# Norm reduction moved to split float32r matmuls, value accumulators spread over three PSUM banks, and the per-unit schedule retimed

A Trainium2 kernel in raw Bass, reviewed for correctness before it was run.

## The reference

~~~python
import numpy as np
import jax
import jax.numpy as jnp
def _softmax(x, axis=-1):
    return jax.nn.softmax(x, axis=axis)
def _gelu(x):
    return jax.nn.gelu(x, approximate=True)
def _silu(x):
    return jax.nn.silu(x)
def _sigmoid(x):
    return jax.nn.sigmoid(x)
def _layernorm(x, axis=-1, eps=1e-05):
    m = jnp.mean(x, axis=axis, keepdims=True)
    v = jnp.var(x, axis=axis, keepdims=True)
    return (x - m) / jnp.sqrt(v + eps)
def _scatter_add(tgt, idx, src, axis=0):
    return tgt.at[idx].add(src)
def _segment_sum(src, seg, n):
    return jax.ops.segment_sum(src, seg, n)
kernel_name = 'mk_adj_resnorm_d1_adj_r2_e441b4'
def setup_inputs(seed: int=0):
    np.random.seed(seed)
    _w = jnp.asarray
    def _rec_inputs():
        import jax
        import jax.numpy as jnp
        _gk = jax.random.key(seed)
        x = 7.22e-05 + 1 * jax.random.normal(jax.random.fold_in(_gk, 1), (8, 1024, 256), jnp.float32)
        _a = jax.random.bernoulli(jax.random.fold_in(_gk, 2), 0.0078125, (1024, 1024))
        _a = jnp.logical_or(_a, jnp.swapaxes(_a, -1, -2))
        _a = jnp.logical_or(_a, jnp.eye(1024, dtype=bool))
        _af = _a.astype(jnp.float32)
        adj = _af
        return (x, adj)
    x, adj = _rec_inputs()
    def _L0_gnn_setup():
        import jax, jax.numpy as jnp
        import numpy as np
        B, N, D = (8, 1024, 256)
        key = jax.random.key(seed)
        k1, k2, k3, k4, k5 = jax.random.split(key, 5)
        neuron_states = jax.random.normal(k1, (B, N, D), dtype=jnp.float32)
        adjacency = jax.random.randint(k2, (N, N), 0, 2).astype(jnp.float32)
        scale = 1.0 / np.sqrt(D)
        Wq = jax.random.normal(k3, (D, D), dtype=jnp.float32) * scale
        Wk = jax.random.normal(k4, (D, D), dtype=jnp.float32) * scale
        Wv = jax.random.normal(k5, (D, D), dtype=jnp.float32) * scale
        return {'neuron_states': neuron_states, 'adjacency': adjacency, 'Wq': Wq, 'Wk': Wk, 'Wv': Wv}
    _L0_gnn_all = _L0_gnn_setup()
    _L0_gnn_in = {k: v for k, v in _L0_gnn_all.items() if k in ('Wq', 'Wk', 'Wv')}
    del _L0_gnn_all
    return {'x': x, 'adj': adj, 'L0_gnn_Wq': _L0_gnn_in['Wq'], 'L0_gnn_Wk': _L0_gnn_in['Wk'], 'L0_gnn_Wv': _L0_gnn_in['Wv']}
def reference(x, adj, L0_gnn_Wq, L0_gnn_Wk, L0_gnn_Wv):
    import jax
    import jax.numpy as jnp
    def _L0_gnn_ref(neuron_states, adjacency, Wq, Wk, Wv):
        import jax, jax.numpy as jnp
        import numpy as np
        B, N, D = (8, 1024, 256)
        q = jnp.einsum('bnd,ed->bne', neuron_states, Wq)
        k = jnp.einsum('bnd,ed->bne', neuron_states, Wk)
        v = jnp.einsum('bnd,ed->bne', neuron_states, Wv)
        rel = jnp.einsum('bnd,bmd->bnm', q, k)
        rel = adjacency.T[None, :, :] * rel
        rel = rel / jnp.linalg.norm(rel, axis=2, keepdims=True)
        return jnp.einsum('bnm,bmd->bnd', rel, v)
    x = _layernorm(x + _L0_gnn_ref(x, adj, L0_gnn_Wq, L0_gnn_Wk, L0_gnn_Wv), axis=-1)
    return x
_drawn_inputs = setup_inputs
def setup_inputs(seed=0):
    import zlib
    import numpy as np
    out = dict(_drawn_inputs(seed))
    spreads = {}
    factors = {}
    for name, (base, spread) in spreads.items():
        noise = np.random.default_rng([zlib.crc32(name.encode()), seed]).standard_normal(out[name].shape)
        drawn = base * np.exp(spread * noise) if base else spread * noise
        out[name] = jnp.asarray(drawn.astype(out[name].dtype))
    for name, factor in factors.items():
        out[name] = (out[name] * factor).astype(out[name].dtype)
    return out
~~~

## The kernel before

This version passed the check below.

~~~python
import numpy as np
import concourse.bass as bass
from concourse import mybir
from contextlib import ExitStack
F32 = mybir.dt.float32
F32R = mybir.dt.float32r
ALU = mybir.AluOpType
ACT = mybir.ActivationFunctionType
B, N, D = 8, 1024, 256
P = 128
KT = D // P
MT = N // P
HALF = N // 2
NT = HALF // P
UNITS = 2 * B
RING = 4
PH = 4
UT = PH + MT
ADDS = MT - 1
EPS = 1e-5
PEEL = 2
BODY = 4
TRIPS = (UNITS - PEEL - 2) // BODY
assert PEEL + BODY * TRIPS == UNITS - 2 and UT % RING == 0
def run_units(eng, unit):
    for u in range(PEEL):
        unit(u, u)
    with eng.Fori(0, TRIPS) as i:
        for s in range(BODY):
            unit(i * BODY + (PEEL + s), (PEEL + s) % BODY)
    for u in range(UNITS - 2, UNITS):
        unit(u, u % BODY)
def build(nc, x, xT, adj, wq, wk, wvT, out):
    ctx = ExitStack()
    with ctx:
        def sb(name, shape, dt=F32):
            return ctx.enter_context(nc.sbuf_tensor(name, shape, dt))
        def bank(name):
            return ctx.enter_context(nc.psum_tensor(name, [P, 512], F32))
        def sem(name):
            return ctx.enter_context(nc.semaphore(name))
        adj_sb = sb("adj_sb", [P, MT, N])
        xt_raw = sb("xt_raw", [P, KT, N])
        xt_hi = [sb(f"xt_hi{i}", [P, KT, N], F32R) for i in range(2)]
        xt_lo = [sb(f"xt_lo{i}", [P, KT, N], F32R) for i in range(2)]
        y_hi = sb("y_hi", [P, KT, N], F32R)
        y_lo = sb("y_lo", [P, KT, N], F32R)
        v_hl = sb("v_hl", [P, MT, 2, D], F32R)
        rel_hi = [sb(f"rel_hi{h}", [P, MT, HALF], F32R) for h in range(2)]
        rel_lo = [sb(f"rel_lo{h}", [P, MT, HALF], F32R) for h in range(2)]
        sq = [sb(f"sq{i}", [P, HALF]) for i in range(2)]
        sqsum = [sb(f"sqsum{h}", [P, HALF]) for h in range(2)]
        xo = [sb(f"xo{h}", [P, NT, D]) for h in range(2)]
        wq_sb = sb("wq_sb", [P, KT, D])
        wk_sb = sb("wk_sb", [P, KT, D])
        wv_raw = sb("wv_raw", [P, KT, D])
        wv_hl = sb("wv_hl", [P, KT, 2, D], F32R)
        g_hi = sb("g_hi", [P, KT, D], F32R)
        g_lo = sb("g_lo", [P, KT, D], F32R)
        ones = sb("ones", [P, 1])
        minus_half = sb("minus_half", [P, NT])
        normsq = [sb(f"normsq{h}", [P, NT]) for h in range(2)]
        rnorm = [sb(f"rnorm{h}", [P, NT]) for h in range(2)]
        stats = [sb(f"stats{i}", [P, 6]) for i in range(2)]
        meanvar = sb("meanvar", [P, NT, 2])
        var_eps = sb("var_eps", [P, NT])
        rstd = [sb(f"rstd{h}", [P, NT]) for h in range(2)]
        shift = [sb(f"shift{h}", [P, NT]) for h in range(2)]
        ring = [bank(f"ring{i}") for i in range(RING)]
        pv = [bank(f"pv{i}") for i in range(2)]
        norm_ps = bank("norm_ps")
        g_ps = bank("g_ps")
        wqk_in = sem("wqk_in")
        wv_in = sem("wv_in")
        adj_in = [sem(f"adj_in{m}") for m in range(MT)]
        xt_in = sem("xt_in")
        x_in = [sem(f"x_in{h}") for h in range(2)]
        stored = [sem(f"stored{h}") for h in range(2)]
        g_done = sem("g_done")
        g_hi_done = sem("g_hi_done")
        g_lo_done = sem("g_lo_done")
        wv_hi_done = sem("wv_hi_done")
        wv_lo_done = sem("wv_lo_done")
        ones_done = sem("ones_done")
        xt_hi_done = sem("xt_hi_done")
        xt0_lo_done = sem("xt0_lo_done")
        xt_lo_done = sem("xt_lo_done")
        tile_full = sem("tile_full")
        masked = sem("masked")
        hi_done = sem("hi_done")
        lo_done = sem("lo_done")
        squared = sem("squared")
        added = sem("added")
        norm_full = sem("norm_full")
        normsq_done = sem("normsq_done")
        rnorm_done = sem("rnorm_done")
        pv_full = sem("pv_full")
        x_added = sem("x_added")
        pv_free = sem("pv_free")
        stats_done = sem("stats_done")
        aggr_done = sem("aggr_done")
        var_done = sem("var_done")
        rstd_done = sem("rstd_done")
        shift_done = sem("shift_done")
        normalised = sem("normalised")
        def batch_rows(t, u, k):
            return t[bass.ds(u * HALF, HALF), :].rearrange("(t p) d -> p t d", p=P)
        x_rows = x.rearrange("b n d -> (b n) d")
        out_rows = out.rearrange("b n d -> (b n) d")
        xT_rows = xT.rearrange("b d n -> (b d) n")
        def half_of(t, h):
            return slice(h * HALF, (h + 1) * HALF)
        def piece(t, i):
            return t[:, i % KT, (i // KT) * HALF:(i // KT + 1) * HALF]
        block = ctx.enter_context(nc.Block())
        @block.sync
        def _(sp):
            def load_xt(b):
                sp.dma_start(xt_raw[:, :, :],
                             xT_rows[bass.ds(b * D, D), :].rearrange("(k p) n -> p k n", p=P)).then_inc(xt_in, 16)
            def load_x(u, k):
                sp.dma_start(xo[k % 2][:, :, :], batch_rows(x_rows, u, k)).then_inc(x_in[k % 2], 16)
            def store(u, k):
                sp.dma_start(batch_rows(out_rows, u, k), xo[k % 2][:, :, :]).then_inc(stored[k % 2], 16)
            sp.dma_start(wq_sb[:, :, :], wq.rearrange("(k p) d -> p k d", p=P)).then_inc(wqk_in, 16)
            sp.dma_start(wk_sb[:, :, :], wk.rearrange("(k p) d -> p k d", p=P)).then_inc(wqk_in, 16)
            load_xt(0)
            for m in range(MT):
                sp.dma_start(adj_sb[:, m, :], adj[m * P:(m + 1) * P, :]).then_inc(adj_in[m], 16)
                if m == 1:
                    sp.dma_start(wv_raw[:, :, :], wvT.rearrange("(k p) d -> p k d", p=P)).then_inc(wv_in, 16)
            def unit(u, k):
                if k % 2 == 0 and not (isinstance(u, int) and u == UNITS - 2):
                    if isinstance(u, int) and u == 0:
                        sp.wait_ge(xt_hi_done, PH)
                        sp.wait_ge(xt0_lo_done, PH)
                    else:
                        sp.wait_ge(xt_hi_done, u * (PH // 2) + PH)
                        sp.wait_ge(xt_lo_done, u * (PH // 2))
                    if isinstance(u, int):
                        load_xt(u // 2 + 1)
                    else:
                        sp.dma_start(xt_raw[:, :, :],
                                     xT_rows[bass.ds(u * (D // 2) + D, D), :].rearrange(
                                         "(k p) n -> p k n", p=P)).then_inc(xt_in, 16)
                if not (isinstance(u, int) and u < 2):
                    sp.wait_ge(normalised, u * NT - NT)
                    store(u - 2, k)
                    if k % 2 == 0:
                        sp.wait_ge(stored[0], u * 8)
                    else:
                        sp.wait_ge(stored[1], u * 8 - 8)
                load_x(u, k)
            run_units(sp, unit)
            sp.wait_ge(normalised, (UNITS - 1) * NT)
            store(UNITS - 2, 0)
            for n in range(NT):
                sp.wait_ge(normalised, (UNITS - 1) * NT + n + 1)
                r0 = (UNITS - 1) * HALF + n * P
                sp.dma_start(out_rows[r0:r0 + P, :], xo[1][:, n, :]).then_inc(stored[1], 16)
            sp.wait_ge(stored[0], 16 * B)
            sp.wait_ge(stored[1], 16 * (B - 1) + 16 * NT)
        @block.tensor
        def _(pe):
            def mm(o, l, r, start, stop):
                return nc.tensor.matmul(o, l, r, start=start, stop=stop)
            pe.wait_ge(wqk_in, 32)
            for dt in range(KT):
                for e in range(KT):
                    last = mm(g_ps[:, dt * D:(dt + 1) * D], wq_sb[:, e, dt * P:(dt + 1) * P], wk_sb[:, e, :],
                              e == 0, e == KT - 1)
            last.then_inc(g_done, 1)
            def project_y(u, k):
                xh, xl = xt_hi[k // 2], xt_lo[k // 2]
                if isinstance(u, int) and u == 0:
                    pe.wait_ge(g_hi_done, 1)
                    pe.wait_ge(g_lo_done, 1)
                for i in range(PH):
                    if isinstance(u, int) and u == 0:
                        if i % KT == 0:
                            pe.wait_ge(xt_hi_done, i + KT)
                            pe.wait_ge(xt0_lo_done, i + KT)
                    else:
                        if i == 0:
                            pe.wait_ge(xt_hi_done, u * (PH // 2) + PH)
                            pe.wait_ge(xt_lo_done, u * (PH // 2))
                        free_rel(u - 1, MT - PH + i)
                    c, e = i // KT, i % KT
                    n_ = slice(c * HALF, (c + 1) * HALF)
                    e_ = slice(e * P, (e + 1) * P)
                    for d in range(KT):
                        mm(ring[i][:, :], g_hi[:, d, e_], xh[:, d, n_], d == 0, False)
                        mm(ring[i][:, :], g_hi[:, d, e_], xl[:, d, n_], False, False)
                        last = mm(ring[i][:, :], g_lo[:, d, e_], xh[:, d, n_], False, d == KT - 1)
                    last.then_inc(tile_full, 1)
            def project_v(u, k):
                xh, xl = xt_hi[k // 2], xt_lo[k // 2]
                if isinstance(u, int) and u == 1:
                    pe.wait_ge(wv_hi_done, 1)
                    pe.wait_ge(wv_lo_done, 1)
                for i in range(PH):
                    free_rel(u - 1, MT - PH + i)
                    for s in range(2):
                        m_ = slice((2 * i + s) * P, (2 * i + s + 1) * P)
                        o = ring[i][:, s * D:(s + 1) * D]
                        for d in range(KT):
                            mm(o, xh[:, d, m_], wv_hl[:, d, 0, :], d == 0, False)
                            mm(o, xh[:, d, m_], wv_hl[:, d, 1, :], False, False)
                            last = mm(o, xl[:, d, m_], wv_hl[:, d, 0, :], False, d == KT - 1)
                    last.then_inc(tile_full, 1)
            def free_rel(u, j):
                pe.wait_ge(lo_done, u * UT + (PH + j + 1))
            def scores(u, k, j):
                if j == 0:
                    pe.wait_ge(lo_done, u * UT + KT)
                elif j < PH:
                    pe.wait_ge(lo_done, u * UT + (j + 1))
                else:
                    free_rel(u, j - PH)
                xh, xl = xt_hi[k // 2], xt_lo[k // 2]
                n_ = slice((k % 2) * HALF, (k % 2 + 1) * HALF)
                m_ = slice(j * P, (j + 1) * P)
                o = ring[j % RING][:, :]
                for d in range(KT):
                    mm(o, xh[:, d, m_], y_hi[:, d, n_], d == 0, False)
                    mm(o, xh[:, d, m_], y_lo[:, d, n_], False, False)
                    last = mm(o, xl[:, d, m_], y_hi[:, d, n_], False, d == KT - 1)
                last.then_inc(tile_full, 1)
            def rel_v(u, k, j):
                n, c, h = j // 2, j % 2, (k - 1) % 2
                if j == 0:
                    pe.wait_ge(lo_done, u * UT + PH if k % 2 else u * UT)
                if c == 0 and not (isinstance(u, int) and u == 1 and n < 2):
                    pe.wait_ge(pv_free, u * NT + (n - NT - 1))
                o = pv[n % 2]
                n_ = slice(n * P, (n + 1) * P)
                for m in range(c * MT // 2, (c + 1) * MT // 2):
                    hi = (o[:, :], rel_hi[h][:, m, n_], v_hl[:, m, :, :].rearrange("p a d -> p (a d)"))
                    lo = (o[:, 0:D], rel_lo[h][:, m, n_], v_hl[:, m, 0, :])
                    if m < MT - 1:
                        mm(*hi, m == 0, False)
                        mm(*lo, False, False)
                    else:
                        mm(*lo, False, False)
                        mm(*hi, False, True).then_inc(pv_full, 1)
            def norms(u, k):
                h = (k - 1) % 2
                pe.wait_ge(added, u * ADDS)
                if isinstance(u, int) and u == 1:
                    pe.wait_ge(ones_done, 1)
                if not (isinstance(u, int) and u < 2):
                    pe.wait_ge(normsq_done, u - 1)
                for n in range(NT):
                    last = mm(norm_ps[:, n:n + 1], sqsum[h][:, n * P:(n + 1) * P], ones[:, :],
                              True, True)
                last.then_inc(norm_full, 1)
            def unit(u, k):
                (project_v if k % 2 else project_y)(u, k)
                first = isinstance(u, int) and u == 0
                for j in range(MT):
                    scores(u, k, j)
                    if first or j == 0:
                        continue
                    if j == 2:
                        norms(u, k)
                    rel_v(u, k, j - 1)
                if not first:
                    rel_v(u, k, MT - 1)
            run_units(pe, unit)
            for j in range(MT):
                if j == 1:
                    norms(UNITS, 0)
                rel_v(UNITS, 0, j)
        @block.scalar
        def _(act):
            def to_hi(dst, src):
                return nc.scalar.activation(dst, src, ACT.Copy)
            act.wait_ge(xt_in, 16)
            for i in range(PH):
                to_hi(piece(xt_hi[0], i), piece(xt_raw, i)).then_inc(xt_hi_done, 1)
            act.wait_ge(g_done, 1)
            to_hi(g_hi[:, :, :].rearrange("p k d -> p (k d)"), g_ps[:, :]).then_inc(g_hi_done, 1)
            act.wait_ge(wv_in, 16)
            to_hi(wv_hl[:, :, 0, :], wv_raw[:, :, :]).then_inc(wv_hi_done, 1)
            def normalise(u, k, n, count):
                act.wait_ge(shift_done, count)
                t = xo[k % 2][:, n, :]
                nc.scalar.activation(t, t, ACT.Identity, bias=shift[k % 2][:, n:n + 1],
                                     scale=rstd[k % 2][:, n:n + 1]).then_inc(normalised, 1)
            def unit(u, k):
                h = k % 2
                for i in range(PH):
                    act.wait_ge(tile_full, u * UT + (i + 1))
                    if h:
                        dst = v_hl[:, 2 * i:2 * i + 2, 0, :]
                        src = ring[i][:, :].rearrange("p (s d) -> p s d", s=2)
                    else:
                        dst, src = piece(y_hi, i), ring[i][:, :]
                    to_hi(dst, src).then_inc(hi_done, 1)
                for j in range(MT):
                    act.wait_ge(masked, u * MT + (j + 1))
                    to_hi(rel_hi[h][:, j, :], ring[j % RING][:, :]).then_inc(hi_done, 1)
                    if j == 0:
                        dst = sqsum[h]
                        if not (isinstance(u, int) and u < 2):
                            act.wait_ge(norm_full, u - 1)
                    else:
                        g = (ADDS * h + j - 1) % 2
                        dst = sq[g]
                        if not (isinstance(u, int) and u == 0 and j < 3):
                            act.wait_ge(added, u * ADDS + (j - 2))
                    nc.scalar.activation(dst[:, :], ring[j % RING][:, :], ACT.Square).then_inc(squared, 1)
                    if j >= 5 and not (isinstance(u, int) and u < 2):
                        for n in ((0,), (1,), (2, 3))[j - 5]:
                            normalise(u - 2, k, n, u - 1)
                    if h and j % 2 == 0 and not (isinstance(u, int) and u == UNITS - 1):
                        i = j // 2
                        if i == 0:
                            act.wait_ge(xt_in, u * 8 + 24)
                        to_hi(piece(xt_hi[(k // 2 + 1) % 2], i), piece(xt_raw, i)).then_inc(xt_hi_done, 1)
            run_units(act, unit)
            for n in range(NT):
                normalise(UNITS - 2, 0, n, UNITS - 1)
            for n in range(NT):
                normalise(UNITS - 1, 1, n, UNITS + n)
        @block.gpsimd
        def _(pool):
            nc.gpsimd.memset(ones[:, :], 1.0).then_inc(ones_done, 1)
            nc.gpsimd.memset(minus_half[:, :], -0.5).then_inc(ones_done, 1)
            pool.wait_ge(ones_done, 2)
            def inverse_norm(w, kw):
                h = kw % 2
                pool.wait_ge(normsq_done, w + 1)
                nc.gpsimd.tensor_tensor(rnorm[h][:, :], normsq[h][:, :], minus_half[:, :],
                                        ALU.pow).then_inc(rnorm_done, 1)
            def inverse_deviation(w, kw, n0, n1, count):
                pool.wait_ge(var_done, count)
                nc.gpsimd.tensor_tensor(rstd[kw % 2][:, n0:n1], var_eps[:, n0:n1], minus_half[:, n0:n1],
                                        ALU.pow).then_inc(rstd_done, 1)
            def unit(u, k):
                h = k % 2
                for j in range(1, MT):
                    pool.wait_ge(squared, u * MT + (j + 1))
                    if not (isinstance(u, int) and u == 0 and j == 1):
                        pool.wait_ge(added, u * ADDS + (j - 1))
                    g = (ADDS * h + j - 1) % 2
                    nc.gpsimd.tensor_tensor(sqsum[h][:, :], sqsum[h][:, :], sq[g][:, :], ALU.add).then_inc(added, 1)
                    if j == 3 and not (isinstance(u, int) and u == 0):
                        inverse_norm(u - 1, (k - 1) % BODY)
                        if not (isinstance(u, int) and u == 1):
                            inverse_deviation(u - 2, (k - 2) % BODY, 0, NT, u - 1)
                    if h and j % 2 == 1 and not (isinstance(u, int) and u == UNITS - 1):
                        i = j // 2
                        nb = (k // 2 + 1) % 2
                        pool.wait_ge(xt_hi_done, u * 2 + (PH - 2 + i + 1))
                        nc.gpsimd.tensor_tensor(piece(xt_lo[nb], i), piece(xt_raw, i),
                                                piece(xt_hi[nb], i).bitcast(F32),
                                                ALU.subtract).then_inc(xt_lo_done, 1)
            run_units(pool, unit)
            inverse_deviation(UNITS - 2, 0, 0, NT, UNITS - 1)
            inverse_norm(UNITS - 1, 1)
            for n in range(NT):
                inverse_deviation(UNITS - 1, 1, n, n + 1, UNITS + n)
        @block.vector
        def _(dve):
            def to_lo(dst, src, hi):
                return nc.vector.tensor_tensor(dst, src, hi.bitcast(F32), ALU.subtract)
            for i in range(PH):
                dve.wait_ge(xt_hi_done, i + 1)
                to_lo(piece(xt_lo[0], i), piece(xt_raw, i), piece(xt_hi[0], i)).then_inc(xt0_lo_done, 1)
            dve.wait_ge(g_hi_done, 1)
            to_lo(g_lo[:, :, :].rearrange("p k d -> p (k d)"), g_ps[:, :],
                  g_hi[:, :, :].rearrange("p k d -> p (k d)")).then_inc(g_lo_done, 1)
            dve.wait_ge(wv_hi_done, 1)
            to_lo(wv_hl[:, :, 1, :], wv_raw[:, :, :], wv_hl[:, :, 0, :]).then_inc(wv_lo_done, 1)
            def mask(u, k, j):
                if isinstance(u, int) and u == 0:
                    dve.wait_ge(adj_in[j], 16)
                dve.wait_ge(tile_full, u * UT + (PH + j + 1))
                t = ring[j % RING][:, :]
                nc.vector.tensor_tensor(t, t, adj_sb[:, j, (k % 2) * HALF:(k % 2 + 1) * HALF],
                                        ALU.mult).then_inc(masked, 1)
            def phase_lo(u, k, i):
                dve.wait_ge(hi_done, u * UT + (i + 1))
                if k % 2:
                    v = v_hl[:, 2 * i:2 * i + 2, :, :]
                    ins = to_lo(v[:, :, 1, :], ring[i][:, :].rearrange("p (s d) -> p s d", s=2), v[:, :, 0, :])
                else:
                    ins = to_lo(piece(y_lo, i), ring[i][:, :], piece(y_hi, i))
                ins.then_inc(lo_done, 1)
            def rel_split(u, k, j):
                dve.wait_ge(squared, u * MT + (j + 1))
                h = k % 2
                to_lo(rel_lo[h][:, j, :], ring[j % RING][:, :], rel_hi[h][:, j, :]).then_inc(lo_done, 1)
            def norm_squares(w, kw):
                h = kw % 2
                dve.wait_ge(norm_full, w + 1)
                nc.vector.tensor_copy(normsq[h][:, :], norm_ps[:, 0:NT]).then_inc(normsq_done, 1)
            def add_x(w, kw, n):
                h = kw % 2
                dve.wait_ge(pv_full, w * NT + (n + 1))
                if n == 0:
                    dve.wait_ge(rnorm_done, w + 1)
                    dve.wait_ge(x_in[h], w * 8 + (8 if h else 16))
                t = xo[h][:, n, :]
                nc.vector.scalar_tensor_tensor(t, pv[n % 2][:, 0:D], rnorm[h][:, n:n + 1], t,
                                               ALU.mult, ALU.add).then_inc(x_added, 1)
            def add_cross(w, kw, n):
                h = kw % 2
                dve.wait_ge(x_added, w * NT + (n + 1))
                t = xo[h][:, n, :]
                nc.vector.scalar_tensor_tensor(t, pv[n % 2][:, D:2 * D], rnorm[h][:, n:n + 1], t,
                                               ALU.mult, ALU.add).then_inc(pv_free, 1)
            def tile_stats(w, kw, n):
                dve.wait_ge(pv_free, w * NT + (n + 1))
                nc.vector.bn_stats(stats[n % 2][:, :], xo[kw % 2][:, n, :]).then_inc(stats_done, 1)
            def tile_aggr(w, kw, n):
                nc.vector.bn_aggr(meanvar[:, n, :], stats[n % 2][:, :]).then_inc(aggr_done, 1)
            def variance(w, n0, n1):
                dve.wait_ge(aggr_done, w * NT + n1)
                nc.vector.tensor_scalar_add(var_eps[:, n0:n1], meanvar[:, n0:n1, 1], EPS).then_inc(var_done, 1)
            def shift_of(w, kw, n0, n1, count):
                h = kw % 2
                dve.wait_ge(rstd_done, count)
                nc.vector.scalar_tensor_tensor(shift[h][:, n0:n1], meanvar[:, n0:n1, 0], -1.0, rstd[h][:, n0:n1],
                                               ALU.mult, ALU.mult).then_inc(shift_done, 1)
            def unit(u, k):
                one = isinstance(u, int) and u == 0
                two = isinstance(u, int) and u == 1
                p, kp = u - 1, (k - 1) % BODY
                q, kq = u - 2, (k - 2) % BODY
                has_p, has_q = not one, not (one or two)
                for i in range(PH):
                    phase_lo(u, k, i)
                    if has_q:
                        if i == 0:
                            add_x(q, kq, 2)
                        elif i == 1:
                            add_cross(q, kq, 2)
                        elif i == 2:
                            tile_stats(q, kq, 2)
                if has_q:
                    dve.wait_ge(stats_done, q * NT + 3)
                mask(u, k, 0)
                if has_q:
                    tile_aggr(q, kq, 2)
                    add_x(q, kq, 3)
                mask(u, k, 1)
                if has_q:
                    add_cross(q, kq, 3)
                rel_split(u, k, 0)
                mask(u, k, 2)
                if has_q:
                    tile_stats(q, kq, 3)
                    dve.wait_ge(stats_done, q * NT + 4)
                rel_split(u, k, 1)
                if has_q:
                    tile_aggr(q, kq, 3)
                mask(u, k, 3)
                if has_p:
                    norm_squares(p, kp)
                if has_q:
                    variance(q, 0, NT)
                rel_split(u, k, 2)
                for j in range(4, MT):
                    n = (j - 4) // 2
                    mask(u, k, j)
                    if has_p:
                        if j % 2 == 0:
                            add_x(p, kp, n)
                        else:
                            tile_stats(p, kp, n)
                            dve.wait_ge(stats_done, p * NT + (n + 1))
                    rel_split(u, k, j - 1)
                    if has_q and j == 4:
                        shift_of(q, kq, 0, NT, q + 1)
                    if has_p:
                        if j % 2 == 0:
                            add_cross(p, kp, n)
                        else:
                            tile_aggr(p, kp, n)
                rel_split(u, k, MT - 1)
            run_units(dve, unit)
            q, kq = UNITS - 2, (UNITS - 2) % BODY
            for n in (2, 3):
                add_x(q, kq, n)
                add_cross(q, kq, n)
                tile_stats(q, kq, n)
                dve.wait_ge(stats_done, q * NT + n + 1)
                tile_aggr(q, kq, n)
            variance(q, 0, NT)
            shift_of(q, kq, 0, NT, q + 1)
            p, kp = UNITS - 1, (UNITS - 1) % BODY
            norm_squares(p, kp)
            for n in range(NT):
                add_x(p, kp, n)
                add_cross(p, kp, n)
                tile_stats(p, kp, n)
                dve.wait_ge(stats_done, p * NT + n + 1)
                tile_aggr(p, kp, n)
                variance(p, n, n + 1)
                shift_of(p, kp, n, n + 1, p + n + 1)
def kernel(x, adj, L0_gnn_Wq, L0_gnn_Wk, L0_gnn_Wv):
    import concourse.bacc as bacc
    from concourse.bass_utils import run_bass_kernel_spmd
    nc = bacc.Bacc("TRN2", target_bir_lowering=False, num_devices=1)
    x = np.ascontiguousarray(x)
    arrays = {
        "x": x,
        "xT": np.ascontiguousarray(x.transpose(0, 2, 1)),
        "adj": np.ascontiguousarray(adj),
        "wq": np.ascontiguousarray(L0_gnn_Wq),
        "wk": np.ascontiguousarray(L0_gnn_Wk),
        "wvT": np.ascontiguousarray(np.asarray(L0_gnn_Wv).T),
    }
    args = [nc.dram_tensor(name, a.shape, F32, kind="ExternalInput").ap() for name, a in arrays.items()]
    out = nc.dram_tensor("out", x.shape, F32, kind="ExternalOutput").ap()
    build(nc, *args, out)
    r = run_bass_kernel_spmd(nc, [arrays], core_ids=[0])
    return r.results[0]["out"]
~~~

## The change

The change replaces the fp32 column-sum matmuls of the row norms by float32r ones, splitting the sum of squares into a rounded high part (ScalarE) and a remainder (GpSimd) that accumulate against a two-column vector of ones. The G product and the norms now share one PSUM bank, and the freed bank gives the relation-times-value product three accumulators, so that TensorE waits less for VectorE. The norms, their inverse and the split of the next batch's `xT` move earlier in each unit, so that the scale is ready before the first output tile needs it.

~~~diff
--- before.py
+++ after.py
@@ -48,17 +48,19 @@
         v_hl = sb("v_hl", [P, MT, 2, D], F32R)
         rel_hi = [sb(f"rel_hi{h}", [P, MT, HALF], F32R) for h in range(2)]
         rel_lo = [sb(f"rel_lo{h}", [P, MT, HALF], F32R) for h in range(2)]
         sq = [sb(f"sq{i}", [P, HALF]) for i in range(2)]
-        sqsum = [sb(f"sqsum{h}", [P, HALF]) for h in range(2)]
+        sqsum = sb("sqsum", [P, HALF])
+        sqsum_hi = sb("sqsum_hi", [P, HALF], F32R)
+        sqsum_lo = sb("sqsum_lo", [P, HALF], F32R)
         xo = [sb(f"xo{h}", [P, NT, D]) for h in range(2)]
         wq_sb = sb("wq_sb", [P, KT, D])
         wk_sb = sb("wk_sb", [P, KT, D])
         wv_raw = sb("wv_raw", [P, KT, D])
         wv_hl = sb("wv_hl", [P, KT, 2, D], F32R)
         g_hi = sb("g_hi", [P, KT, D], F32R)
         g_lo = sb("g_lo", [P, KT, D], F32R)
-        ones = sb("ones", [P, 1])
+        ones = sb("ones", [P, 2], F32R)
         minus_half = sb("minus_half", [P, NT])
         normsq = [sb(f"normsq{h}", [P, NT]) for h in range(2)]
         rnorm = [sb(f"rnorm{h}", [P, NT]) for h in range(2)]
         stats = [sb(f"stats{i}", [P, 6]) for i in range(2)]
@@ -66,11 +68,11 @@
         var_eps = sb("var_eps", [P, NT])
         rstd = [sb(f"rstd{h}", [P, NT]) for h in range(2)]
         shift = [sb(f"shift{h}", [P, NT]) for h in range(2)]
         ring = [bank(f"ring{i}") for i in range(RING)]
-        pv = [bank(f"pv{i}") for i in range(2)]
-        norm_ps = bank("norm_ps")
-        g_ps = bank("g_ps")
+        pv_a, pv_b, pv_c = (bank(f"pv_{i}") for i in "abc")
+        pv = [pv_a, pv_b, pv_c, pv_b]
+        g_norm = bank("g_norm")
         wqk_in = sem("wqk_in")
         wv_in = sem("wv_in")
         adj_in = [sem(f"adj_in{m}") for m in range(MT)]
         xt_in = sem("xt_in")
@@ -90,8 +92,10 @@
         hi_done = sem("hi_done")
         lo_done = sem("lo_done")
         squared = sem("squared")
         added = sem("added")
+        sum_hi_done = sem("sum_hi_done")
+        sum_lo_done = sem("sum_lo_done")
         norm_full = sem("norm_full")
         normsq_done = sem("normsq_done")
         rnorm_done = sem("rnorm_done")
         pv_full = sem("pv_full")
@@ -166,9 +170,9 @@
                 return nc.tensor.matmul(o, l, r, start=start, stop=stop)
             pe.wait_ge(wqk_in, 32)
             for dt in range(KT):
                 for e in range(KT):
-                    last = mm(g_ps[:, dt * D:(dt + 1) * D], wq_sb[:, e, dt * P:(dt + 1) * P], wk_sb[:, e, :],
+                    last = mm(g_norm[:, dt * D:(dt + 1) * D], wq_sb[:, e, dt * P:(dt + 1) * P], wk_sb[:, e, :],
                               e == 0, e == KT - 1)
             last.then_inc(g_done, 1)
             def project_y(u, k):
                 xh, xl = xt_hi[k // 2], xt_lo[k // 2]
@@ -229,11 +233,13 @@
             def rel_v(u, k, j):
                 n, c, h = j // 2, j % 2, (k - 1) % 2
                 if j == 0:
                     pe.wait_ge(lo_done, u * UT + PH if k % 2 else u * UT)
-                if c == 0 and not (isinstance(u, int) and u == 1 and n < 2):
-                    pe.wait_ge(pv_free, u * NT + (n - NT - 1))
-                o = pv[n % 2]
+                if c == 0 and n == 3:
+                    pe.wait_ge(pv_free, u * NT - NT + 2)
+                elif c == 0 and not (isinstance(u, int) and u == 1):
+                    pe.wait_ge(pv_free, u * NT - 2 * NT + (1, 4, 3)[n])
+                o = pv[n]
                 n_ = slice(n * P, (n + 1) * P)
                 for m in range(c * MT // 2, (c + 1) * MT // 2):
                     hi = (o[:, :], rel_hi[h][:, m, n_], v_hl[:, m, :, :].rearrange("p a d -> p (a d)"))
                     lo = (o[:, 0:D], rel_lo[h][:, m, n_], v_hl[:, m, 0, :])
@@ -243,34 +249,34 @@
                     else:
                         mm(*lo, False, False)
                         mm(*hi, False, True).then_inc(pv_full, 1)
             def norms(u, k):
-                h = (k - 1) % 2
-                pe.wait_ge(added, u * ADDS)
+                pe.wait_ge(sum_lo_done, u)
                 if isinstance(u, int) and u == 1:
                     pe.wait_ge(ones_done, 1)
                 if not (isinstance(u, int) and u < 2):
                     pe.wait_ge(normsq_done, u - 1)
                 for n in range(NT):
-                    last = mm(norm_ps[:, n:n + 1], sqsum[h][:, n * P:(n + 1) * P], ones[:, :],
-                              True, True)
+                    o = g_norm[:, 2 * n:2 * n + 2]
+                    mm(o, sqsum_hi[:, n * P:(n + 1) * P], ones[:, :], True, False)
+                    last = mm(o, sqsum_lo[:, n * P:(n + 1) * P], ones[:, :], False, True)
                 last.then_inc(norm_full, 1)
             def unit(u, k):
                 (project_v if k % 2 else project_y)(u, k)
                 first = isinstance(u, int) and u == 0
                 for j in range(MT):
                     scores(u, k, j)
+                    if j == 0 and not first:
+                        norms(u, k)
                     if first or j == 0:
                         continue
-                    if j == 2:
-                        norms(u, k)
                     rel_v(u, k, j - 1)
                 if not first:
                     rel_v(u, k, MT - 1)
             run_units(pe, unit)
-            for j in range(MT):
-                if j == 1:
-                    norms(UNITS, 0)
+            rel_v(UNITS, 0, 0)
+            norms(UNITS, 0)
+            for j in range(1, MT):
                 rel_v(UNITS, 0, j)
         @block.scalar
         def _(act):
             def to_hi(dst, src):
@@ -278,19 +284,26 @@
             act.wait_ge(xt_in, 16)
             for i in range(PH):
                 to_hi(piece(xt_hi[0], i), piece(xt_raw, i)).then_inc(xt_hi_done, 1)
             act.wait_ge(g_done, 1)
-            to_hi(g_hi[:, :, :].rearrange("p k d -> p (k d)"), g_ps[:, :]).then_inc(g_hi_done, 1)
+            to_hi(g_hi[:, :, :].rearrange("p k d -> p (k d)"), g_norm[:, :]).then_inc(g_hi_done, 1)
             act.wait_ge(wv_in, 16)
             to_hi(wv_hl[:, :, 0, :], wv_raw[:, :, :]).then_inc(wv_hi_done, 1)
             def normalise(u, k, n, count):
                 act.wait_ge(shift_done, count)
                 t = xo[k % 2][:, n, :]
                 nc.scalar.activation(t, t, ACT.Identity, bias=shift[k % 2][:, n:n + 1],
                                      scale=rstd[k % 2][:, n:n + 1]).then_inc(normalised, 1)
+            def split_sum(u):
+                act.wait_ge(added, u * ADDS)
+                if not (isinstance(u, int) and u < 2):
+                    act.wait_ge(norm_full, u - 1)
+                to_hi(sqsum_hi[:, :], sqsum[:, :]).then_inc(sum_hi_done, 1)
             def unit(u, k):
                 h = k % 2
                 for i in range(PH):
+                    if i == 2 and not (isinstance(u, int) and u == 0):
+                        split_sum(u)
                     act.wait_ge(tile_full, u * UT + (i + 1))
                     if h:
                         dst = v_hl[:, 2 * i:2 * i + 2, 0, :]
                         src = ring[i][:, :].rearrange("p (s d) -> p s d", s=2)
@@ -300,11 +313,11 @@
                 for j in range(MT):
                     act.wait_ge(masked, u * MT + (j + 1))
                     to_hi(rel_hi[h][:, j, :], ring[j % RING][:, :]).then_inc(hi_done, 1)
                     if j == 0:
-                        dst = sqsum[h]
-                        if not (isinstance(u, int) and u < 2):
-                            act.wait_ge(norm_full, u - 1)
+                        dst = sqsum
+                        if not (isinstance(u, int) and u < 1):
+                            act.wait_ge(sum_lo_done, u)
                     else:
                         g = (ADDS * h + j - 1) % 2
                         dst = sq[g]
                         if not (isinstance(u, int) and u == 0 and j < 3):
@@ -312,21 +325,22 @@
                     nc.scalar.activation(dst[:, :], ring[j % RING][:, :], ACT.Square).then_inc(squared, 1)
                     if j >= 5 and not (isinstance(u, int) and u < 2):
                         for n in ((0,), (1,), (2, 3))[j - 5]:
                             normalise(u - 2, k, n, u - 1)
-                    if h and j % 2 == 0 and not (isinstance(u, int) and u == UNITS - 1):
-                        i = j // 2
+                    if h and j < PH and not (isinstance(u, int) and u == UNITS - 1):
+                        i = j
                         if i == 0:
                             act.wait_ge(xt_in, u * 8 + 24)
                         to_hi(piece(xt_hi[(k // 2 + 1) % 2], i), piece(xt_raw, i)).then_inc(xt_hi_done, 1)
             run_units(act, unit)
+            split_sum(UNITS)
             for n in range(NT):
                 normalise(UNITS - 2, 0, n, UNITS - 1)
             for n in range(NT):
                 normalise(UNITS - 1, 1, n, UNITS + n)
         @block.gpsimd
         def _(pool):
-            nc.gpsimd.memset(ones[:, :], 1.0).then_inc(ones_done, 1)
+            nc.gpsimd.memset(ones[:, :].bitcast(F32), 1.0).then_inc(ones_done, 1)
             nc.gpsimd.memset(minus_half[:, :], -0.5).then_inc(ones_done, 1)
             pool.wait_ge(ones_done, 2)
             def inverse_norm(w, kw):
                 h = kw % 2
@@ -336,27 +350,32 @@
             def inverse_deviation(w, kw, n0, n1, count):
                 pool.wait_ge(var_done, count)
                 nc.gpsimd.tensor_tensor(rstd[kw % 2][:, n0:n1], var_eps[:, n0:n1], minus_half[:, n0:n1],
                                         ALU.pow).then_inc(rstd_done, 1)
+            def split_sum(u):
+                pool.wait_ge(sum_hi_done, u + 1)
+                nc.gpsimd.tensor_tensor(sqsum_lo[:, :], sqsum[:, :], sqsum_hi[:, :].bitcast(F32),
+                                        ALU.subtract).then_inc(sum_lo_done, 1)
             def unit(u, k):
                 h = k % 2
                 for j in range(1, MT):
                     pool.wait_ge(squared, u * MT + (j + 1))
                     if not (isinstance(u, int) and u == 0 and j == 1):
                         pool.wait_ge(added, u * ADDS + (j - 1))
                     g = (ADDS * h + j - 1) % 2
-                    nc.gpsimd.tensor_tensor(sqsum[h][:, :], sqsum[h][:, :], sq[g][:, :], ALU.add).then_inc(added, 1)
-                    if j == 3 and not (isinstance(u, int) and u == 0):
+                    nc.gpsimd.tensor_tensor(sqsum[:, :], sqsum[:, :], sq[g][:, :], ALU.add).then_inc(added, 1)
+                    if j == 1 and not (isinstance(u, int) and u == 0):
                         inverse_norm(u - 1, (k - 1) % BODY)
-                        if not (isinstance(u, int) and u == 1):
-                            inverse_deviation(u - 2, (k - 2) % BODY, 0, NT, u - 1)
-                    if h and j % 2 == 1 and not (isinstance(u, int) and u == UNITS - 1):
-                        i = j // 2
+                    if j == 3 and not (isinstance(u, int) and u < 2):
+                        inverse_deviation(u - 2, (k - 2) % BODY, 0, NT, u - 1)
+                    if h and j in (1, 2, 4, 5) and not (isinstance(u, int) and u == UNITS - 1):
+                        i = (1, 2, 4, 5).index(j)
                         nb = (k // 2 + 1) % 2
                         pool.wait_ge(xt_hi_done, u * 2 + (PH - 2 + i + 1))
                         nc.gpsimd.tensor_tensor(piece(xt_lo[nb], i), piece(xt_raw, i),
                                                 piece(xt_hi[nb], i).bitcast(F32),
                                                 ALU.subtract).then_inc(xt_lo_done, 1)
+                split_sum(u)
             run_units(pool, unit)
             inverse_deviation(UNITS - 2, 0, 0, NT, UNITS - 1)
             inverse_norm(UNITS - 1, 1)
             for n in range(NT):
@@ -368,9 +387,9 @@
             for i in range(PH):
                 dve.wait_ge(xt_hi_done, i + 1)
                 to_lo(piece(xt_lo[0], i), piece(xt_raw, i), piece(xt_hi[0], i)).then_inc(xt0_lo_done, 1)
             dve.wait_ge(g_hi_done, 1)
-            to_lo(g_lo[:, :, :].rearrange("p k d -> p (k d)"), g_ps[:, :],
+            to_lo(g_lo[:, :, :].rearrange("p k d -> p (k d)"), g_norm[:, :],
                   g_hi[:, :, :].rearrange("p k d -> p (k d)")).then_inc(g_lo_done, 1)
             dve.wait_ge(wv_hi_done, 1)
             to_lo(wv_hl[:, :, 1, :], wv_raw[:, :, :], wv_hl[:, :, 0, :]).then_inc(wv_lo_done, 1)
             def mask(u, k, j):
@@ -394,23 +413,23 @@
                 to_lo(rel_lo[h][:, j, :], ring[j % RING][:, :], rel_hi[h][:, j, :]).then_inc(lo_done, 1)
             def norm_squares(w, kw):
                 h = kw % 2
                 dve.wait_ge(norm_full, w + 1)
-                nc.vector.tensor_copy(normsq[h][:, :], norm_ps[:, 0:NT]).then_inc(normsq_done, 1)
+                nc.vector.tensor_copy(normsq[h][:, :], g_norm[:, 0:2 * NT:2]).then_inc(normsq_done, 1)
             def add_x(w, kw, n):
                 h = kw % 2
                 dve.wait_ge(pv_full, w * NT + (n + 1))
                 if n == 0:
                     dve.wait_ge(rnorm_done, w + 1)
                     dve.wait_ge(x_in[h], w * 8 + (8 if h else 16))
                 t = xo[h][:, n, :]
-                nc.vector.scalar_tensor_tensor(t, pv[n % 2][:, 0:D], rnorm[h][:, n:n + 1], t,
+                nc.vector.scalar_tensor_tensor(t, pv[n][:, 0:D], rnorm[h][:, n:n + 1], t,
                                                ALU.mult, ALU.add).then_inc(x_added, 1)
             def add_cross(w, kw, n):
                 h = kw % 2
                 dve.wait_ge(x_added, w * NT + (n + 1))
                 t = xo[h][:, n, :]
-                nc.vector.scalar_tensor_tensor(t, pv[n % 2][:, D:2 * D], rnorm[h][:, n:n + 1], t,
+                nc.vector.scalar_tensor_tensor(t, pv[n][:, D:2 * D], rnorm[h][:, n:n + 1], t,
                                                ALU.mult, ALU.add).then_inc(pv_free, 1)
             def tile_stats(w, kw, n):
                 dve.wait_ge(pv_free, w * NT + (n + 1))
                 nc.vector.bn_stats(stats[n % 2][:, :], xo[kw % 2][:, n, :]).then_inc(stats_done, 1)
@@ -445,8 +464,10 @@
                 if has_q:
                     tile_aggr(q, kq, 2)
                     add_x(q, kq, 3)
                 mask(u, k, 1)
+                if has_p:
+                    norm_squares(p, kp)
                 if has_q:
                     add_cross(q, kq, 3)
                 rel_split(u, k, 0)
                 mask(u, k, 2)
@@ -456,10 +477,8 @@
                 rel_split(u, k, 1)
                 if has_q:
                     tile_aggr(q, kq, 3)
                 mask(u, k, 3)
-                if has_p:
-                    norm_squares(p, kp)
                 if has_q:
                     variance(q, 0, NT)
                 rel_split(u, k, 2)
                 for j in range(4, MT):
~~~

## The check

The check is the build for the chip, then a run in the instruction-level simulator with its race detector on. The run must end, and the outputs must be finite and agree with the reference within bounds. The ways it can end:

A. it passes
B. a data race: two accesses to the same memory (SBUF, PSUM or DRAM) that nothing orders, a PSUM bank conflict among them
C. a semaphore race: a wait that different increments can meet, or an increment or clear that is not ordered with a wait and can change what the wait sees
D. deadlock or hang: instructions wait on each other for ever, whether the build finds the cycle, the simulator stops, or the run times out
E. NaN or inf turns up in an output or on the way
F. wrong values: finite, but they differ from the reference by more than the check allows
G. a read of memory that was never written or still holds another tile's data, or an access out of bounds
H. the build refuses the kernel: no space, an operand or instruction that the hardware rules do not allow, or a check of the builder such as low-precision accumulation
I. the chip stops the program with an error

## The review, before the run

**`sqsum`, now a single buffer.** ScalarE overwrites it at `j == 0` of unit u after `act.wait_ge(sum_lo_done, u)`.
- That count is reached by GpSimd's `split_sum(u-1)`, the last reader. It had itself waited for `sum_hi_done >= u`, so ScalarE's own read is covered.
- ScalarE reads the sum only after `added >= u * ADDS`, which is all seven adds of unit u-1.
- GpSimd's read after its own last add is ordered through the same chain.

**`sqsum_hi` and `sqsum_lo`.** ScalarE rewrites the high part after `norm_full >= u - 1`, which is `norms(u-1)`, its last TensorE reader. GpSimd rewrites the low part after `sum_hi_done >= u + 1`. ScalarE raised that count only after `norm_full >= u`, so TensorE has finished with the old low part. Each semaphore has one incrementing engine.

**Cycles.** `norms(u)` follows `scores(u, 0)` and needs `sum_lo_done >= u`.
- That needs ScalarE at `i == 2` of unit u, hence of unit u only the first two projection tiles, and the finished adds of unit u-1.
- VectorE's `norm_squares(p)` sits after `mask(u, 1)`, whose score tile TensorE issues after `norms(u)`.
- GpSimd's `inverse_norm(u-1)` at `j == 1` comes after the first add, and needs only `mask(u, 1)` and earlier work.
- In the tail, GpSimd's `split_sum(15)` waits for 16. ScalarE supplies it with `split_sum(UNITS)` before any `normalise`, needing `added >= 112` and `norm_full >= 15`. Both are met.

**`pv = [pv_a, pv_b, pv_c, pv_b]`.** `pv_free` reaches 4w+n+1 after `add_cross(w, n)`. TensorE in unit u fills w = u-1.
- For n = 0, 1, 2 the wait is 4(u-2) plus 1, 4, 3: the last readers of a, b and c.
- For n = 3 it is 4(u-1)+2, the n = 1 reader of `pv_b` in the same w.
- At u = 1 only n = 3 waits, for 2.
- In the tail the waits are 57, 60, 59 and 62. `add_cross(14, 3)` gives 60 and `add_cross(15, 1)` gives 62, neither needing later TensorE work.

**`g_norm`.** `project_y(0)` waits for `g_hi_done` and `g_lo_done`, so G is read out before the first norm. Later writes wait for `normsq_done >= u - 1`. Each column pair opens with start and adds its low part before the next start clears the bank's bits, which is the order the Trainium skill's PSUM page requires. Columns 0, 2, 4 and 6 are the ones that `0:2 * NT:2` reads.

**Early `xT` split.** In odd u, ScalarE raises `xt_hi_done` to 2u+3+i at j = i. GpSimd waits for that same number at j = 1, 2, 4, 5, never ahead of ScalarE. SP's totals per odd unit stay at four. The buffer's last TensorE reads were in unit u-2, behind `tile_full`, `masked` and `squared`.

**`rnorm` and `normsq` reuse.** `add_cross(u-3, 3)` ran in VectorE's unit u-1 and was awaited through `pv_free` before `norm_squares(u-1)`. Overwriting `rnorm` earlier is therefore ordered. `normsq` reuse is behind the `rnorm_done` wait in `add_x`.

**Space.** SBUF grows by 2 KiB, from about 198 to about 200 KiB per partition, under the roughly 208 KiB that the skill's SBUF page calls usable. PSUM holds 4 + 3 + 1 = 8 banks.

**Numerics.** High plus low keeps nearly the whole fp32 sum, 1.0 is exact in float32r, and accumulation is fp32. Nothing is read unwritten.

**Least trusted place.** `nc.gpsimd.memset(ones[:, :].bitcast(F32), 1.0)` is the only float32r matmul operand written through an fp32 view. Every other one is written by an instruction with a float32r output. A builder rule that such operands must come from a rounding producer would refuse it, but no line shown states that rule, and the bit pattern needs no rounding. The two-column moving operand is the other new shape. Its even width looks legal.

A 0.70, B 0.04, C 0.01, D 0.04, E 0.01, F 0.03, G 0.01, H 0.15, I 0.01

Forecast: A

## The result

The version passed the check.

## Which parts matter

Each of these was run through the same check:

- the change without its part at lines 304 to 328 (from `dst = sqsum[h]`) of the kernel before: was refused by the build ("IndexError: too many indices for AP: access pattern is 1-dimensional, but 2 were indexed /   line 280, in build: @block.scalar /   line 334, in _: run_units(act, unit)")

## Why

The version passed the build, the race detector and the comparison. The orders below are read from the code. The slips named are "not run".

**One `sqsum` in place of two.** It has three kinds of use: ScalarE writes it at `j == 0`, GpSimd adds into it, and both read it for the split.
- The new guard `act.wait_ge(sum_lo_done, u)` makes the overwrite wait for `split_sum(u-1)` on GpSimd, which is the last reader. That reader had itself waited for ScalarE's read, by `pool.wait_ge(sum_hi_done, u + 1)`.
- The old guard, `norm_full` at `u - 1`, covers only `norms(u-1)`. It would leave GpSimd's subtraction for the previous unit unordered with the new square, a data race.

**Counts of the split.** ScalarE raises `sum_hi_done` once in each of units 1 to 15, and once more in `split_sum(UNITS)`, 16 in all. GpSimd's sixteen calls wait for 1 to 16. Without the tail call, the last GpSimd wait and then `norms(UNITS, 0)` would never be met.

**Place of `norms` on TensorE.** In code order a unit holds the projection, `scores(u, k, 0)`, then `norms(u, k)`. ScalarE first takes projection tiles 0 and 1, then calls `split_sum(u)` at `i == 2`. TensorE, waiting for `sum_lo_done`, therefore waits on work whose tiles it has already issued. With `norms` ahead of the projection, TensorE would wait for a split that stands behind ScalarE's wait on those tiles: a deadlock.

**Three accumulators, four tiles.** `pv = [pv_a, pv_b, pv_c, pv_b]` uses one bank twice in a unit.
- Tile 3 waits for `u * NT - NT + 2`, the `add_cross` of tile 1 in the same set.
- Tile 1 waits for `4(u-2) + 4`, the `add_cross` of tile 3 in the set before.
- Had the middle entry of `(1, 4, 3)` been 2, TensorE could have opened `pv_b` while VectorE still read tile 3 from it.
- The `n == 3` branch stands before the `u == 1` exemption. Under that exemption, the first set would have lost its wait for 2.

**`g_norm`.** The G product is read out before `project_y` of unit 0 proceeds, by the waits on `g_hi_done` and `g_lo_done`. Later sets wait for `normsq_done`. Inside a set, each column pair runs high then low before the next start. The Trainium skill's PSUM page says a start clears the written-bits of the whole bank in the quadrants written. On a chip, all four high matmuls first and then all four lows would have made the lows of the first three pairs overwrite their sums. The norms there would be wrong, and a remainder sum that came out negative would go into `pow` with exponent -0.5.

**The `ones` operand.** `nc.gpsimd.memset(ones[:, :].bitcast(F32), 1.0)` writes a float32r operand through an fp32 view. The build accepted it.

**The run with a part left out.** Without lines 304 to 328 the build stops with "too many indices for AP: access pattern is 1-dimensional, but 2 were indexed". The left-over `dst = sqsum[h]` takes a row of what is now one tensor, and `dst[:, :]` then fails. This shows only that the ScalarE part must follow the buffer's change from a list to one tensor. It does not test the new `sum_lo_done` wait, ScalarE's side of the earlier `xT` split, the tail call or the memset through `bitcast(F32)`, which lay in the same part.

The evidence does not settle which waits are strictly needed, whether a one-column `ones` would have been accepted, or whether the retiming is faster.

## On a chip

No run on a chip is shown, so the accuracy of the float32r split and of the GpSimd `pow` on the hardware stays open. The Trainium skill's PSUM page says that engines meeting in one bank and quadrant raise an error and spoil data, so `pv_b` and `g_norm` rest on the semaphore waits read in the code.

## The review in hindsight

The forecast was right. The deciding steps were the ones done with numbers. The `pv_free` targets were matched to the last reader of each bank, tail values 57, 60, 59 and 62 included. `sum_hi_done` was followed to 16 in the tail. The `norms` wait was traced back to ScalarE's `i == 2`, which closed the cycle question.

The review also checked the guard on `sqsum` against GpSimd, its last reader; TensorE, the engine behind the old wait, no longer reads it. Collapsing the two buffers made that the real question.

The place it trusted least, the memset through `bitcast(F32)`, could not be closed by a line of code. It kept H at 0.15 and said why, and the build then accepted it. The remark that the even width of `ones` "looks legal" was likewise an opinion. The pass shows that width 2 is accepted, and shows nothing about width 1.

## What to carry to other kernels

When a double buffer becomes a single one, list every reader again and check that the wait covers each of them; the engine that the old wait named may no longer be the last. When tiles share a PSUM bank unevenly, work out for each tile which count marks the last reader of its own bank, in the first and last trips too. When several accumulation groups share a bank and quadrant, finish each before the next start, because the Trainium skill's PSUM page says a start clears the bits of the whole bank there. Carry a buffer's new shape into every use: the run with one part left out was refused at the build.
